# A change to a kernel

A Trainium2 kernel in raw Bass. Each change is traced through the code before it is run; then its result is given, and at the end why.

## The inputs

The reference program's inputs, by name, type and shape:

~~~text
x: float32 [32, 32, 512]
cond_128: float32 [32, 128]
fside_S_0: float32 [32]
L0_cond_weight: float32 [32, 8, 9]
L0_cond_c_weight: float32 [32, 128]
L0_ffn_w_gate: float32 [8, 170, 64]
L0_ffn_w_up: float32 [8, 170, 64]
L0_ffn_w_down: float32 [8, 64, 170]
L1_cond_W0: float32 [128, 128]
L1_cond_b0: float32 [128]
L1_cond_W1: float32 [128, 128]
L1_cond_b1: float32 [128]
L1_cond_W2: float32 [128, 8]
L1_cond_b2: float32 [8]
L1_cond_weight: float32 [8, 32, 32, 1]
L1_cond_bias_k: float32 [8, 32]
L1_ffn_gate_w: float32 [32, 512]
L1_ffn_expert_w: float32 [32, 512, 512]
L1_ffn_expert_b: float32 [32, 512]
~~~

## The kernel

This version passes the check below. Parts that the changes do not touch are left out, as marked.

~~~python
import concourse.bass as bass
from concourse import mybir
from contextlib import ExitStack
F32 = mybir.dt.float32
F32R = mybir.dt.float32r
BF16 = mybir.dt.bfloat16
I32 = mybir.dt.int32
U32 = mybir.dt.uint32
ALU = mybir.AluOpType
ACT = mybir.ActivationFunctionType
AX = mybir.AxisListType
P = 128
NB, CH, D = 32, 32, 512
TOK = NB * CH
NT = TOK // P
NPT = P // CH
R = D // P
TAPS = 9
QW = P + 2
OCT = 8
IN8, HID8, OUT8 = D // OCT, 170, D // OCT
OB = P // OCT
HC = -(-HID8 // OB)
HALF = TOK // 2
TPH = NT // 2
BW = HC * IN8
KC = 8
E = 32
DC = D // P
U = 8
NW = 2 * U
# ... lines 32 to 37 stand in the diff
PADROW = 1 << 20
NA, QUAD, PAIR = 16, P // 4, P // 2
# ... lines 40 to 66 left out
C_ONE = C_THR + CHUNKS
# ... lines 68 to 77 left out
def split(ap, group):
    out, at = [], 0
    for _, w in GROUPS[group]:
# ... lines 81 to 83 left out
def build_adaln_ffn(nc, a):
    ctx = ExitStack()
    with ctx:
# ... lines 87 to 95 left out
        def region(size):
            at = cur[0]
# ... lines 98 to 100 left out
        def put(name, shape, dt, at):
            return nc.alloc_sbuf_tensor_at(name, shape, dt, offset=at)
# ... lines 103 to 110 left out
            def put(self, name, shape, dt):
                n = 4 if dt != BF16 else 2
                for s in shape[1:]:
                    n *= s
                t = put(name, shape, dt, self.at)
                self.at += -(-n // 32) * 32
                assert self.at <= self.end, name
                return t
        MB = R * HC * P * 4
        YB = R * TOK * 4
        r_w = region(EARLY * DC * D * 4)
        r_m = region(2 * MB)
        mg = put("mg", [P, R, HC, P], F32R, r_m)
        mu = put("mu", [P, R, HC, P], F32R, r_m + MB)
        r_y = region(2 * YB)
        y0hi = put("y0hi", [P, R, TOK], F32R, r_y)
        y0lo = put("y0lo", [P, R, TOK], F32R, r_y + YB)
        r_h = region(2 * HC * HALF * 4)
        hhi = put("hhi", [P, HC, HALF], F32R, r_h)
        hlo = put("hlo", [P, HC, HALF], F32R, r_h + HC * HALF * 4)
        md = own("md", [P, HC, D], F32R)
        acc = own("acc", [P, NT, D], F32)
        r_t = region(4 * D * 4)
        stmp = put("stmp", [P, 2, D], F32, r_t)
        htmp = put("htmp", [P, 2, D], F32, r_t + 2 * D * 4)
        combT = put("combT", [P, 2, P], F32, r_t)
        r_yr = region(2 * D * 4)
# ... lines 138 to 154 stand in the diff
        perm, wrep, bkr = split(mix[:], "mix")
        perm = perm.bitcast(BF16).rearrange("p (k o) -> p k o", k=OCT)
# ... lines 157 to 162 stand in the diff
        yg = [ex.put(f"yg{i}", [P, D], F32) for i in range(FIRST)]
        xT = [ex.put(f"xT{i}", [P, DC, P], F32) for i in range(2)]
        res = [ex.put(f"res{i}", [P, D], F32) for i in range(U - 1)]
# ... lines 166 to 169 left out
        before = ex.put("before", [E, XMAX], F32)
# ... lines 171 to 177 left out
        parts = put("parts", [P, NT, 2, D], F32, r_w)
# ... lines 179 to 187 left out
        attx = own("attx", [P, NT, KC], F32)
        aggb = own("aggb", [P, NT], F32)
        small = own("small", [P, 46], F32)
        att, sm, wsc, thr, nthr, sud, gap_th, sidf, mx, keyc, cols = (
            small[:, at:at + w] for at, w in ((0, KC), (8, 4), (12, 3), (15, 3), (18, 3), (21, 1), (22, 2), (24, 2), (26, 8), (34, 1), (35, 8)))
        att, sm, keyc, cols = att[0:NB], sm[0:NB], keyc[0:E], cols[0:E]
# ... lines 194 to 204 left out
        at_rank_row = own("at_rank_row", [P, E], F32)
        at_rank, rank_row = at_rank_row[0:E], at_rank_row[:]
# ... lines 207 to 215 stand in the diff
        XT, RS = bank[0:2], bank[2:4]
        COMBT = (BT, BY)
        def logit_bank(j):
            return DN[0] if j == TPH - 1 else G[0]
        def position_bank(j):
            return DN[0] if j in (TPH - 2, TPH - 1) else (UU[0] if j < TPH else G[0])
        def sem(name):
            return ctx.enter_context(nc.semaphore(name))
# ... lines 224 to 241 stand in the diff
        y_mm, y_done, yt_mm, yt_done, lg_mm = (sem(s) for s in ("y_mm", "y_done", "yt_mm", "yt_done", "lg_mm"))
        y_stored = [sem(f"y_stored{i}") for i in range(2)]
        gap_done, th_done, choice_done, pos_mm, pos_done, slots_done, combt_done, eb_mm, acc2_done = (
            sem(s) for s in ("gap_done", "th_done", "choice_done", "pos_mm", "pos_done", "slots_done", "combt_done", "eb_mm", "acc2_done"))
        recs_out = sem("recs_out")
        combt_mm, amat_done = sem("combt_mm"), sem("amat_done")
        cnt_mm, more_done, incl_mm, before_done, list_mm, todo_done = (
            sem(s) for s in ("cnt_mm", "more_done", "incl_mm", "before_done", "list_mm", "todo_done"))
        recs_in = [sem(f"recs_in{g}") for g in range(len(RECS))]
        hist_mm, rank_done, order_mm, order_done, offset_done = (sem(s) for s in ("hist_mm", "rank_done", "order_mm", "order_done", "offset_done"))
        further_in = [sem(f"further_in{u}") for u in range(XU)]
        yg_in = [sem(f"yg_in{b}") for b in range(U)]
        res_out = [sem(f"res_out{b}") for b in range(U)]
        part_in = [sem(f"part_in{j}") for j in range(NT)]
        pool_steps = sem("pool_steps")
        xt_mm, xt_done, r_mm, res_done = (sem(s) for s in ("xt_mm", "xt_done", "r_mm", "res_done"))
# ... lines 258 to 264 stand in the diff
        ones = cf[:, C_ONE:C_ONE + P]
        def recs_group(t):
# ... lines 267 to 284 stand in the diff
            sp.dma_start(slots.rearrange("(c p e) w -> p c (e w)", p=P, e=E),
                         a["pads"].unsqueeze(1).to_broadcast([P, CHUNKS + 1, 4 * E])).then_inc(pads_in, 16)
            def load_w(r):
                b = buffer(r)
                e = sp.value_load(order[0:1, r:r + 1], min_val=0, max_val=E - 1)
                if r >= NA:
                    sp.wait_ge(w_in[b], 16)
                    sp.wait_ge(r_mm, released(b))
                sp.dma_start(wbuf[b][:], a["w"][bass.ds(e, 1)].rearrange("a p c d -> p (a c) d")).then_inc(w_in[b], 16)
            def load_recs(g):
                t0, t1 = RECS[g - 1] if g else 0, RECS[g]
                for p0, w, r, pos in TILES[t0]:
                    sp.dma_start(recs[p0:p0 + w, t0:t1], slots_v[pos:pos + w, r:r + t1 - t0]).then_inc(recs_in[g], 16)
            def store_y(j):
                sp.wait_ge(y_done, j + 1)
                sp.dma_start(y_tab[P * j:P * (j + 1)], yv[:, j % 2]).then_inc(y_stored[j % 2], 16)
# ... lines 301 to 306 stand in the diff
                        load_w(r)
                    sp.wait_ge(u_mm, 2 * HC)
                    sp.wait_ge(g_mm, 2 * HC)
                    sp.wait_ge(recs_out, 2 * TPH * 16)
# ... lines 311 to 328 left out
            with sp.If(bodies > 0):
                with sp.Fori(1, bodies + 1) as g:
                    for u in range(XU):
# ... lines 332 to 334 left out
                        sp.wait_ge(res_out[u], g * 16 + 16 * (len(range(u, TS, U)) - 1))
                        load_further(r, c, u)
                        sp.wait_ge(r_mm, g * XU + (TS + u - 2 * XU + 1))
                        sp.dma_start(wbuf[u][:], a["w"][bass.ds(e, 1)].rearrange("a p c d -> p (a c) d")).then_inc(w_in[u], 16)
            for b in range(U):
                static = len(range(b, TS, U))
                sp.wait_ge(res_out[b], bodies * 16 + 16 * static if b < XU else 16 * static)
            for j in range(NT):
# ... lines 343 to 348 stand in the diff
                pool.wait_ge(slots_done, j + 1)
                for k in range(2):
                    pool.indirect_dma_start(out=slots, out_offset=bass.IndirectOffsetOnAxis(ap=sid[:, j, k:k + 1], axis=0),
                                            in_=rec[:, j, k], in_offset=None).then_inc(recs_out, 16)
            last_early, last_token, last_row = pool.to_reg(HALF - 1), pool.to_reg(TOK - 1), pool.to_reg(2 * TOK - 1)
            def gather(n, b, slot, first=False):
# ... lines 355 to 398 left out
                        scatter(g * XU + (TS + u - XU), u, TS + u)
        @block.scalar
# ... lines 401 to 446 stand in the diff
                    act.wait_ge(h_done, n - 1)
                nc.scalar.activation(stmp[:, n % 2], G[n % 2][:], ACT.Silu, scale=wsc[:, 0:1]).then_inc(silu_done, 1)
            def hid_hi(n):
                act.wait_ge(h_done, n + 1)
                nc.scalar.activation(hhi[:, n % HC], htmp[:, n % 2], ACT.Copy).then_inc(hhi_done, 1)
            def y_evac(j):
                act.wait_ge(y_mm, j + 1)
                if j == 0:
                    act.wait_ge(y0lo_done, NT)
# ... lines 456 to 459 left out
            def yt_evac(j):
# ... lines 461 to 463 left out
                nc.scalar.activation(yT[:].rearrange("p c t -> p (c t)"), BT[:], ACT.Copy).then_inc(yt_done, 1)
            def combt_evac(half):
                act.wait_ge(combt_mm, half + 1)
                if half == 0:
                    act.wait_ge(hlo_done, 2 * HC)
                nc.scalar.activation(combT[:, half], COMBT[half][:, 0:P], ACT.Copy).then_inc(combt_done, 1)
# ... lines 470 to 484 stand in the diff
                        if c == 1:
                            yt_evac(TPH - 1)
# ... lines 487 to 526 left out
        def _(dve):
            chain = [0]
            def link(*results):
                for ins in results:
# ... lines 531 to 562 stand in the diff
                nc.vector.tensor_tensor(bd[:, t].rearrange("p (b o) -> p b o", b=NPT),
# ... lines 564 to 604 stand in the diff
                if n >= 2:
                    dve.wait_ge(hhi_done, n - 1)
                    dve.wait_ge(hlo_done, n - 1)
                nc.vector.tensor_tensor(htmp[:, n % 2], UU[n % 2][:], stmp[:, n % 2], ALU.mult).then_inc(h_done, 1)
            def hid_lo(n):
                dve.wait_ge(hhi_done, n + 1)
                nc.vector.tensor_tensor(hlo[:, n % HC], htmp[:, n % 2], hhi[:, n % HC].bitcast(F32), ALU.subtract).then_inc(hlo_done, 1)
# ... lines 612 to 671 left out
            for half in range(2):
                for c in range(HC):
                    n = half * HC + c
                    if half == 1:
# ... lines 676 to 687 left out
                        if c == 7:
                            place(1)
# ... lines 690 to 700 stand in the diff
                    if t >= 2:
                        choose(j - 2)
# ... lines 703 to 758 left out
            link(nc.vector.tensor_scalar(junk[0:1, 0:XMAX // XU], cf[0:1, C_IO:C_IO + XMAX:XU], lst[:, 4 * XMAX:4 * XMAX + 1], 0.0, ALU.is_lt, ALU.add,
                                         accum_out=lg[0:1, 0:1]))
# ... lines 761 to 772 left out
            for j in range(NT):
                dve.wait_ge(part_in[j], 16)
                link(nc.vector.tensor_tensor(acc[:, j], acc[:, j], parts[:, j, 0], ALU.add))
                nc.vector.tensor_tensor(acc[:, j], acc[:, j], parts[:, j, 1], ALU.add).then_inc(sum_done, 1)
# ... lines 777 to 869 stand in the diff
                    pe.wait_ge(y_done, j)
                mm(BY[:], bd[:, j], acc[:, j], start=True, stop=True).then_inc(y_mm, 1)
# ... lines 872 to 898 left out
            def bias(half):
# ... lines 900 to 918 left out
            def across(t, n, b, half_, bank_):
# ... lines 920 to 957 left out
            def down(j):
# ... lines 959 to 970 left out
                for c in range(HC):
# ... lines 972 to 974 left out
                    for part, h in enumerate((hhi, hlo)):
                        v = mm(DN[j % 2][:], h[:, c, P * t:P * (t + 1)], md[:, c], start=(c == 0 and part == 0), stop=(c == HC - 1 and part == 1))
                    if c == HC - 1:
                        v.then_inc(d_mm, 1)
# ... lines 979 to 999 stand in the diff
            positions(NT - 2)
# ... lines 1001 to 1061 left out
def layouts(i):
# ... lines 1063 to 1068 left out
    xp = np.zeros((4, R, per, NB, QW), f)
# ... lines 1070 to 1075 left out
    wc = np.zeros((R, per, 3, 4, R, per), f)
# ... lines 1077 to 1082 left out
    out["wc"] = np.tile(wc.reshape(CH, 3, P), (4, 1, 1))
# ... lines 1084 to 1089 left out
    base = np.zeros((P, 3, BW), f)
# ... lines 1091 to 1099 left out
    o["b01"] = np.stack([i["L1_cond_b0"], i["L1_cond_b1"]], 1)
    o["w0"], o["w1"], o["w2"] = i["L1_cond_W0"], i["L1_cond_W1"], i["L1_cond_W2"]
    o["wrep"] = np.tile(i["L1_cond_weight"][..., 0].transpose(2, 1, 0), (NPT, 1, 1))
    o["bkr"] = np.tile(i["L1_cond_bias_k"].T, (NPT, 1))
    o["gwt"] = i["L1_ffn_gate_w"].T.reshape(DC, P, E).transpose(1, 0, 2)
    out["w"] = i["L1_ffn_expert_w"].reshape(E, D, DC, P).transpose(0, 3, 2, 1)
# ... lines 1106 to 1114 stand in the diff
    for n in range(1, OCT):
        S[0, n, n] = S[n, 0, n] = 1
        S[n, n, 0] = -1
# ... lines 1118 to 1121 left out
    perm = np.zeros((OCT, OB, OCT, OCT, OB), f)
# ... lines 1123 to 1145 left out
    for group, parts in GROUPS.items():
# ... lines 1147 to 1163 left out
~~~

## The check

Each version is built for the chip and then run in the instruction-level simulator with its race detector on. The run must end, and the outputs must be finite and agree with the reference within bounds. A version can fail by a data race, a semaphore race, a deadlock, NaN or inf, wrong values, a read of memory that it has not written, or a refusal by the build. The simulator fills memory that was never written with NaN and refuses most reads of bytes that still belong to an earlier tile. The race detector takes semaphore waits and drains, with what follows from them, as order. Queue order serves between TensorE's matmuls and transposes, except in the row-tile case below; on another engine it does not order a compute instruction's write after an earlier compute instruction's read, whatever the distance. It also counts as data races, when nothing orders them, two engines on one PSUM bank and 32-partition quadrant, reads included; two matmuls from different row tiles of one tiling mode into one bank and quadrant; and two Pool instructions in which different Q7 cores both read or both write the same 16 partitions, the cores being counted from each operand's start partition. A wait on an engine's compute instruction covers its earlier compute instructions. Most reads of SBUF or PSUM bytes last written under another tensor's name are refused, padding included.

## Change 1, to the kernel above

~~~diff
--- before.py
+++ after.py
@@ -32,6 +32,9 @@
 EARLY, MIDDLE, SOON = 3, 9, 12
 LAG = 5
 XU = 2
+FILLS = 10
+CUT = 6
+FIRST_TILES = (2, 3, 0, 1, 4, 5, 6, 7)
 CHUNKS = TOK // P
 XMAX = 32
 assert 2 * TOK // P + E // 2 <= XMAX
@@ -138,17 +141,18 @@
         yv = put("yv", [P, 2, D], F32, r_yr)
         yT = own("yT", [P, DC, P], F32)
         su = Cursor(r_h, 2 * HC * HALF * 4)
-        xp = su.put("xp", [P, NB, QW], F32)
-        base = su.put("base", [P, 3, BW], F32)
-        wc = su.put("wc", [P, 3, P], F32)
+        xp_first = su.put("xp_first", [P, NB // 2, QW], F32)
         nets = su.put("nets", [P, NETS], F32)
-        cbt = su.put("cbt", [P, NB], F32)
-        sel = su.put("sel", [NB, NT, P], F32)
+        sel = su.put("sel", [NB, P + NT * KC], F32)
+        att_by_tile = su.put("att_by_tile", [NB, NT, KC], F32)
+        att_raw = su.put("att_raw", [NB, KC], F32)
         cond, cwt, w0s, w1s, w2s, b01, rows = split(nets[:], "nets")
         h1, h2 = (su.put(n, [P, NB], F32) for n in ("h1", "h2"))
         asum = su.put("asum", [P, 3], F32)
+        base = put("base", [P, 3, BW], F32, r_h + 2 * HC * HALF * 4 - 3 * BW * 4)
+        assert su.at <= r_h + 2 * HC * HALF * 4 - 3 * BW * 4
         low = put("low", [P, BW], F32, r_t)
-        mag = put("mag", [P, BW], F32, r_t + 2 * D * 4)
+        fill = put("fill", [P, 512], BF16, r_t + 2 * D * 4)
         sw = Cursor(r_w, EARLY * DC * D * 4)
         tern = sw.put("tern", [P, 3, BW], BF16)
         mix = sw.put("mix", [P, MIX], F32)
@@ -157,6 +161,12 @@
         wrep = wrep.rearrange("p (o k) -> p o k", k=KC)
         prod = sw.put("prod", [P, CH, KC], F32)
         aggt = sw.put("aggt", [P, CH], F32)
+        wc = sw.put("wc", [P, 3, P], F32)
+        xp_second = sw.put("xp_second", [P, NB // 2, QW], F32)
+        xps = (xp_first, xp_second)
+        mag = sw.put("mag", [P, BW], F32)
+        low_rest = sw.put("low_rest", [P, BW], F32)
+        cbt = sw.put("cbt", [P, NB], F32)
         convs = put("convs", [P, 2, NPT, P], F32, r_yr)
         ex = Cursor(r_w, EARLY * DC * D * 4 + 2 * MB + 2 * YB)
         wbuf = [ex.put(f"wbuf{b}", [P, DC, D], F32) for b in range(MIDDLE)]
@@ -207,9 +217,12 @@
         below = own("below", [E, E], F32)
         order = own("order", [1, E], I32)
         bank = [ctx.enter_context(nc.psum_tensor(f"bank{i}", [P, 512], F32)) for i in range(8)]
-        CONV = bank[0:2]
-        PG, PU = bank[2:4], bank[5:7]
+        CONV = bank
+        ACROSS = {2: bank[4], 3: bank[7], 0: bank[5], 1: bank[6], 4: bank[4], 5: bank[5], 6: bank[6], 7: bank[7]}
+        PG, PU = bank[5:7], bank[2:4]
         PD = (bank[4], bank[7])
+        NETS_BANK, SCALE_BANK = bank[4], bank[7]
+        SCALES = (SCALE_BANK[:, NB:NB + 1], SCALE_BANK[:, NB + 1:NB + 2], NETS_BANK[:, 0:1])
         G, UU, DN = bank[0:2], bank[2:4], bank[5:7]
         BY, BT = bank[4], bank[7]
         EBB = DN + [BT, BY]
@@ -224,18 +237,21 @@
         wc_in, cf_in, nets_in, mix_in, sel_in, kept_in, eb_in = (
             sem(s) for s in ("wc_in", "cf_in", "nets_in", "mix_in", "sel_in", "kept_in", "eb_in"))
         base_in = [sem(f"base_in{m}") for m in range(3)]
-        XPG = (0, 1, 2, 4, 8)
-        xp_in = [sem(f"xp_in{g}") for g in range(len(XPG) - 1)]
+        xp_in = [sem(f"xp_in{half}") for half in range(2)]
+        perm_in = sem("perm_in")
+        fill_set, cbt_done = sem("fill_set"), sem("cbt_done")
         acc_in = sem("acc_in")
         pads_in = sem("pads_in")
         w_in = [sem(f"w_in{b}") for b in range(NW)]
         dve_chain = sem("dve_chain")
         ctx_mm = sem("ctx_mm")
         h1_mm, h1_done, h2_mm, h2_done = (sem(s) for s in ("h1_mm", "h1_done", "h2_mm", "h2_done"))
-        att_mm, att_max, att_exp, att_done = (sem(s) for s in ("att_mm", "att_max", "att_exp", "att_done"))
+        att_mm, att_out, att_max, att_exp, att_done = (sem(s) for s in ("att_mm", "att_out", "att_max", "att_exp", "att_done"))
         attx_mm, attx_done, mix_done = (sem(s) for s in ("attx_mm", "attx_done", "mix_done"))
-        asum_done, scale_mm, thr_done, tern_done = (sem(s) for s in ("asum_done", "scale_mm", "thr_done", "tern_done"))
-        pg_mm, pg_done, pu_mm, pu_done, pd_mm, pd_done = (sem(s) for s in ("pg_mm", "pg_done", "pu_mm", "pu_done", "pd_mm", "pd_done"))
+        asum_done, scale_mm, thr_done, tern_done, low_done, tern_rest = (
+            sem(s) for s in ("asum_done", "scale_mm", "thr_done", "tern_done", "low_done", "tern_rest"))
+        pg_mm, pg_done, pu_mm, pd_mm = (sem(s) for s in ("pg_mm", "pg_done", "pu_mm", "pd_mm"))
+        pu_even, pu_odd, pu_rest, pd_low, pd_high = (sem(s) for s in ("pu_even", "pu_odd", "pu_rest", "pd_low", "pd_high"))
         conv_mm, convs_done, across_mm, y0hi_done, y0lo_done = (sem(s) for s in ("conv_mm", "convs_done", "across_mm", "y0hi_done", "y0lo_done"))
         g_mm, u_mm, silu_done, h_done, hhi_done, hlo_done = (sem(s) for s in ("g_mm", "u_mm", "silu_done", "h_done", "hhi_done", "hlo_done"))
         d_mm, acc_done = sem("d_mm"), sem("acc_done")
@@ -258,7 +274,12 @@
         sum_done, out_done = sem("sum_done"), sem("out_done")
         def by_token(y0, g):
             return y0[:, :, P * g:P * (g + 1)].rearrange("p r (m o) -> p r m o", o=CH // 4)
-        from_across = BT[:].rearrange("p (m r o) -> p r m o", r=R, o=CH // 4)
+        def from_across(t):
+            return ACROSS[t][:].rearrange("p (m r o) -> p r m o", r=R, o=CH // 4)
+        def chunks(c0, c1):
+            return lambda of: of.rearrange("p (r c o) -> p r c o", r=R, o=OB)[:, :, c0:c1]
+        def in_bank(b, c0, c1):
+            return b[:, 0:R * (c1 - c0) * OB].rearrange("p (r c o) -> p r c o", r=R, o=OB)
         ident = cf[:, C_ID:C_ID + P]
         iota = cf[:, C_IO:C_IO + E]
         bmask = cf[:, C_MK:C_MK + NPT]
@@ -267,18 +288,27 @@
             g = next(i for i, end in enumerate(RECS) if t < end)
             return recs_in[g], 16 * len(TILES[t])
         block = ctx.enter_context(nc.Block())
-        BESIDE_TABLES = {0: ("across", 1), 2: ("across", 2), 3: ("conv", 2), 4: ("across", 3), 6: ("across", 4), 7: ("conv", 3),
-                         8: ("across", 5), 10: ("across", 6), 12: ("across", 7)}
+        MIXED = {4: (0,), 5: (1,), 6: (2, 3), 7: (4,), 9: (5,), 10: (6, 7)}
+        def beside(c):
+            first, second = [], []
+            if c < 4:
+                first += [("gate", 2 * c), ("up", 2 * c)]
+                second += [("gate", 2 * c + 1), ("up", 2 * c + 1)]
+            if 2 <= c < 6:
+                first += [("down", 2 * c - 4)]
+                second += [("down", 2 * c - 3)]
+            return first, second
         @block.sync
         def _(sp):
+            sp.dma_start(base[:, 0], a["base"][:, 0]).then_inc(base_in[0], 16)
+            sp.dma_start(mix[:, 0:OCT * P // 2], a["mix"][:, 0:OCT * P // 2]).then_inc(perm_in, 16)
             sp.dma_start(wc[:], a["wc"]).then_inc(wc_in, 16)
-            for n, (g0, g1) in enumerate(zip(XPG, XPG[1:])):
-                sp.dma_start(xp[:, NPT * g0:NPT * g1], a["xp"][:, NPT * g0:NPT * g1]).then_inc(xp_in[n], 16)
-                if n == 0:
-                    for m in range(3):
-                        sp.dma_start(base[:, m], a["base"][:, m]).then_inc(base_in[m], 16)
-                    sp.dma_start(mix[:], a["mix"]).then_inc(mix_in, 16)
+            sp.dma_start(xp_first[:], a["xp"][:, 0:NB // 2]).then_inc(xp_in[0], 16)
+            for m in range(1, 3):
+                sp.dma_start(base[:, m], a["base"][:, m]).then_inc(base_in[m], 16)
             sp.dma_start(sel[:], a["sel"]).then_inc(sel_in, 16)
+            sp.dma_start(mix[:, OCT * P // 2:], a["mix"][:, OCT * P // 2:]).then_inc(mix_in, 16)
+            sp.dma_start(xp_second[:], a["xp"][:, NB // 2:]).then_inc(xp_in[1], 16)
             sp.dma_start(kept[:], a["kept"]).then_inc(kept_in, 16)
             sp.dma_start(eb[:], a["eb"]).then_inc(eb_in, 16)
             sp.dma_start(acc[:], a["x"].rearrange("(j p) d -> p j d", p=P)).then_inc(acc_in, 16)
@@ -301,6 +331,7 @@
             for j in range(NT):
                 if j == TPH:
                     sp.wait_ge(pd_mm, OCT)
+                    sp.wait_ge(conv_mm, 2)
                     sp.wait_ge(mix_done, NT)
                     sp.wait_ge(order_done, 1)
                     for r in range(EARLY):
@@ -343,6 +374,18 @@
                 sp.dma_start(parts[:, j], r_tab_v[:, j]).then_inc(part_in[j], 16)
         @block.gpsimd
         def _(pool):
+            def quantize_rest(i, m, c0, c1):
+                pool.wait_ge(thr_done, m + 1)
+                if i:
+                    pool.wait_ge(tern_rest, i)
+                of = chunks(c0, c1) if m < 2 else (lambda whole: whole)
+                nc.gpsimd.tensor_scalar(of(low_rest[:]), of(base[:, m]), nthr[:, m:m + 1], None, ALU.is_lt).then_inc(low_done, 1)
+                nc.gpsimd.tensor_scalar(of(tern[:, m]), of(base[:, m]), thr[:, m:m + 1], None, ALU.is_gt).then_inc(low_done, 1)
+                pool.wait_ge(low_done, 2 * i + 2)
+                nc.gpsimd.tensor_tensor(of(tern[:, m]), of(tern[:, m]), of(low_rest[:]), ALU.subtract).then_inc(tern_rest, 1)
+            quantize_rest(0, 0, CUT, HC)
+            quantize_rest(1, 1, CUT, HC)
+            quantize_rest(2, 2, 0, HC)
             pool.wait_ge(pads_in, 16)
             pool.wait_ge(kept_in, 16)
             def keep_record(j):
@@ -401,46 +444,39 @@
         def _(act):
             act.dma_start(nets[:], a["nets"]).then_inc(nets_in, 16)
             act.dma_start(cf[:], a["cf"]).then_inc(cf_in, 16)
-            for m in range(3):
-                act.wait_ge(base_in[m], 16)
-                if m:
-                    act.wait_ge(asum_done, m)
-                nc.scalar.activation(mag[:], base[:, m], ACT.Abs, accum_out=asum[:, m:m + 1]).then_inc(asum_done, 1)
-            def conv_hi(g):
-                act.wait_ge(across_mm, g + 1)
-                nc.scalar.activation(by_token(y0hi, g), from_across, ACT.Copy).then_inc(y0hi_done, 1)
+            def conv_hi(i):
+                act.wait_ge(across_mm, i + 1)
+                nc.scalar.activation(by_token(y0hi, FIRST_TILES[i]), from_across(FIRST_TILES[i]), ACT.Copy).then_inc(y0hi_done, 1)
             for hm, bcol, h, hd in ((h1_mm, 0, h1, h1_done), (h2_mm, 1, h2, h2_done)):
                 act.wait_ge(hm, 1)
-                nc.scalar.activation(h[:], BY[:, NB * bcol:NB * (bcol + 1)], ACT.Gelu, bias=b01[:, bcol:bcol + 1]).then_inc(hd, 1)
-                if bcol == 0:
-                    conv_hi(0)
+                nc.scalar.activation(h[:], NETS_BANK[:, NB * bcol:NB * (bcol + 1)], ACT.Gelu, bias=b01[:, bcol:bcol + 1]).then_inc(hd, 1)
+            act.wait_ge(att_mm, 1)
+            nc.scalar.activation(att_raw[:], NETS_BANK[0:NB, 64:64 + KC], ACT.Copy).then_inc(att_out, 1)
+            def gate_table(k):
+                act.wait_ge(pg_mm, k + 1)
+                nc.scalar.activation(mg[:, :, 0:CUT, OB * k:OB * (k + 1)], in_bank(PG[k % 2], 0, CUT), ACT.Copy).then_inc(pg_done, 1)
+            def gate_rest(k):
+                act.wait_ge(pg_mm, OCT + k + 1)
+                nc.scalar.activation(mg[:, :, CUT:HC, OB * k:OB * (k + 1)], in_bank(PG[0], CUT, HC), ACT.Copy).then_inc(pg_done, 1)
             def up_table(k):
                 act.wait_ge(pu_mm, k + 1)
-                nc.scalar.activation(mu[:, 2:4, :, OB * k:OB * (k + 1)],
-                                     PU[1][:, 0:BW // 2].rearrange("p (r c o) -> p r c o", r=2, o=OB), ACT.Copy).then_inc(pu_done, 1)
-            def gate_table(k):
-                act.wait_ge(pg_mm, k + 1)
-                for h_ in range(2):
-                    v = nc.scalar.activation(mg[:, 2 * h_:2 * h_ + 2, :, OB * k:OB * (k + 1)],
-                                             PG[h_][:, 0:BW // 2].rearrange("p (r c o) -> p r c o", r=2, o=OB), ACT.Copy)
-                v.then_inc(pg_done, 1)
-            def down_table(k):
+                nc.scalar.activation(mu[:, :, 0:CUT, OB * k:OB * (k + 1)], in_bank(PU[0], 0, CUT), ACT.Copy).then_inc(pu_even, 1)
+            def down_low(k):
                 act.wait_ge(pd_mm, k + 1)
-                for h_, (c0, c1) in enumerate(((0, 6), (6, HC))):
-                    v = nc.scalar.activation(md[:, c0:c1, OUT8 * k:OUT8 * (k + 1)],
-                                             PD[h_][:, 0:(c1 - c0) * OUT8].rearrange("p (c o) -> p c o", o=OUT8), ACT.Copy)
-                v.then_inc(pd_done, 1)
-            for g in range(NT):
-                gate_table(g)
-                if g + 1 < NT:
-                    conv_hi(g + 1)
-                up_table(g)
-                if g == 1:
-                    act.wait_ge(att_max, 1)
-                    nc.scalar.activation(att, BY[0:NB, 64:64 + KC], ACT.Exp, bias=sm[:, 1:2], accum_out=sm[:, 2:3]).then_inc(att_exp, 1)
-                if g == 4:
-                    act.wait_ge(attx_mm, 1)
-                    nc.scalar.activation(attx[:].rearrange("p g k -> p (g k)"), BY[:, P:P + NT * KC], ACT.Copy).then_inc(attx_done, 1)
+                nc.scalar.activation(md[:, 0:CUT, OUT8 * k:OUT8 * (k + 1)],
+                                     PD[0][:, 0:CUT * OUT8].rearrange("p (c o) -> p c o", o=OUT8), ACT.Copy).then_inc(pd_low, 1)
+            for k in range(OCT):
+                gate_table(k)
+            conv_hi(0)
+            up_table(0)
+            conv_hi(1)
+            up_table(2)
+            conv_hi(2)
+            conv_hi(3)
+            up_table(4)
+            up_table(6)
+            act.wait_ge(att_max, 1)
+            nc.scalar.activation(att, att_raw[:], ACT.Exp, bias=sm[:, 1:2], accum_out=sm[:, 2:3]).then_inc(att_exp, 1)
             def silu(n):
                 act.wait_ge(g_mm, n + 1)
                 if n >= 2:
@@ -470,15 +506,26 @@
             def weight_tanh(j):
                 act.wait_ge(gap_done, j + 1)
                 nc.scalar.activation(th, gap, ACT.Tanh, scale=0.5).then_inc(th_done, 1)
-            act.wait_ge(tern_done, 3)
+            act.wait_ge(tern_done, 2)
             for half in range(2):
                 for c in range(HC):
                     n = half * HC + c
-                    if half == 0 and 1 <= c <= OCT:
-                        down_table(c - 1)
-                    silu(n)
                     if c >= 1:
                         hid_hi(n - 1)
+                    silu(n)
+                    if half == 0:
+                        if c == 0:
+                            act.wait_ge(attx_mm, 1)
+                            nc.scalar.activation(attx[:].rearrange("p g k -> p (g k)"), SCALE_BANK[:, 0:NT * KC], ACT.Copy).then_inc(attx_done, 1)
+                        for part in beside(c):
+                            for kind, k in part:
+                                if kind == "gate":
+                                    gate_rest(k)
+                                if kind == "down":
+                                    down_low(k)
+                        if c in (7, 8):
+                            conv_hi(2 * c - 10)
+                            conv_hi(2 * c - 9)
                     if half == 1:
                         if c == 0:
                             y_evac(TPH - 1)
@@ -531,32 +578,45 @@
                     chain[0] += 1
                     ins.then_inc(dve_chain, 1)
                 dve.wait_ge(dve_chain, chain[0])
-            dve.wait_ge(cf_in, 16)
-            dve.wait_ge(ctx_mm, 1)
-            link(nc.vector.tensor_copy(cbt[:], PU[1][:, 0:NB]))
-            def scales(m0, m1):
-                dve.wait_ge(scale_mm, min(m0 + 1, 2))
-                link(nc.vector.tensor_scalar(wsc[:, m0:m1], PU[0][:, m0:m1], 1.0 / (OCT * HID8 * IN8), None, ALU.mult))
+            nc.vector.memset(fill[:], 1.0).then_inc(fill_set, 1)
+            def magnitudes(m):
+                dve.wait_ge(base_in[m], 16)
+                if m:
+                    dve.wait_ge(asum_done, m)
+                nc.vector.scalar_tensor_tensor(mag[:], base[:, m], -1.0, base[:, m], ALU.mult, ALU.max, accum_out=asum[:, m:m + 1]).then_inc(asum_done, 1)
+            def scales(m):
+                dve.wait_ge(scale_mm, m + 1)
+                link(nc.vector.tensor_scalar(wsc[:, m:m + 1], SCALES[m], 1.0 / (OCT * HID8 * IN8), None, ALU.mult))
+                link(nc.vector.tensor_scalar(thr[:, m:m + 1], wsc[:, m:m + 1], 0.5, None, ALU.mult),
+                     nc.vector.tensor_scalar(nthr[:, m:m + 1], wsc[:, m:m + 1], -0.5, None, ALU.mult))
                 nc.vector.engine_nop().then_inc(thr_done, 1)
-                link(nc.vector.tensor_scalar(thr[:, m0:m1], wsc[:, m0:m1], 0.5, None, ALU.mult),
-                     nc.vector.tensor_scalar(nthr[:, m0:m1], wsc[:, m0:m1], -0.5, None, ALU.mult))
-            def quantize(m):
-                link(nc.vector.tensor_scalar(low[:], base[:, m], nthr[:, m:m + 1], None, ALU.is_lt))
-                nc.vector.scalar_tensor_tensor(tern[:, m], base[:, m], thr[:, m:m + 1], low[:], ALU.is_gt, ALU.subtract).then_inc(tern_done, 1)
-                dve.wait_ge(tern_done, m + 1)
-            def conv_evac(g):
-                dve.wait_ge(conv_mm, g // 2 + 1)
-                if g >= 2:
-                    dve.wait_ge(across_mm, g - 1)
-                nc.vector.tensor_tensor(convs[:, g % 2], CONV[g % 2][:].rearrange("p (n q) -> p n q", n=NPT),
+            def quantize_first(m):
+                of = chunks(0, CUT)
+                if m:
+                    dve.wait_ge(tern_done, m)
+                link(nc.vector.tensor_scalar(of(low[:]), of(base[:, m]), nthr[:, m:m + 1], None, ALU.is_lt))
+                nc.vector.scalar_tensor_tensor(of(tern[:, m]), of(base[:, m]), thr[:, m:m + 1], of(low[:]), ALU.is_gt, ALU.subtract).then_inc(tern_done, 1)
+            def conv_evac(i):
+                g = FIRST_TILES[i]
+                dve.wait_ge(conv_mm, g // TPH + 1)
+                if i >= 2:
+                    dve.wait_ge(across_mm, i - 1)
+                nc.vector.tensor_tensor(convs[:, i % 2], CONV[g][:].rearrange("p (n q) -> p n q", n=NPT),
                                         cbt[:, NPT * g:NPT * (g + 1)].unsqueeze(2).to_broadcast([P, NPT, P]), ALU.add).then_inc(convs_done, 1)
-            def conv_lo(g):
-                dve.wait_ge(y0hi_done, g + 1)
-                nc.vector.tensor_tensor(by_token(y0lo, g), from_across, by_token(y0hi, g).bitcast(F32), ALU.subtract).then_inc(y0lo_done, 1)
+            def conv_lo(i):
+                g = FIRST_TILES[i]
+                dve.wait_ge(y0hi_done, i + 1)
+                nc.vector.tensor_tensor(by_token(y0lo, g), from_across(g), by_token(y0hi, g).bitcast(F32), ALU.subtract).then_inc(y0lo_done, 1)
             def up_table(k):
                 dve.wait_ge(pu_mm, k + 1)
-                nc.vector.tensor_copy(mu[:, 0:2, :, OB * k:OB * (k + 1)],
-                                      PU[0][:, 0:BW // 2].rearrange("p (r c o) -> p r c o", r=2, o=OB)).then_inc(pu_done, 1)
+                nc.vector.tensor_copy(mu[:, :, 0:CUT, OB * k:OB * (k + 1)], in_bank(PU[1], 0, CUT)).then_inc(pu_odd, 1)
+            def up_rest(k):
+                dve.wait_ge(pu_mm, OCT + k + 1)
+                nc.vector.tensor_copy(mu[:, :, CUT:HC, OB * k:OB * (k + 1)], in_bank(PG[1], CUT, HC)).then_inc(pu_rest, 1)
+            def down_high(k):
+                dve.wait_ge(pd_mm, k + 1)
+                nc.vector.tensor_copy(md[:, CUT:HC, OUT8 * k:OUT8 * (k + 1)],
+                                      PD[1][:, 0:(HC - CUT) * OUT8].rearrange("p (c o) -> p c o", o=OUT8)).then_inc(pd_high, 1)
             def mixed_kernel(t):
                 link(nc.vector.tensor_tensor(prod[:], wrep, attx[:, t].unsqueeze(1).to_broadcast([P, CH, KC]), ALU.mult))
                 link(nc.vector.tensor_reduce(aggt[:], prod[:], AX.X, ALU.add))
@@ -564,41 +624,36 @@
                                         aggt[:].unsqueeze(1).to_broadcast([P, NPT, CH]),
                                         bmask.unsqueeze(2).to_broadcast([P, NPT, CH]), ALU.mult).then_inc(mix_done, 1)
                 dve.wait_ge(mix_done, t + 1)
-            scales(0, 1)
-            quantize(0)
+            magnitudes(0)
+            scales(0)
+            quantize_first(0)
+            dve.wait_ge(ctx_mm, 1)
+            nc.vector.tensor_copy(cbt[:], SCALE_BANK[:, 0:NB]).then_inc(cbt_done, 1)
+            dve.wait_ge(cbt_done, 1)
+            magnitudes(1)
+            scales(1)
             conv_evac(0)
-            conv_evac(1)
-            scales(1, 3)
+            quantize_first(1)
+            for i in range(1, TPH):
+                conv_evac(i)
+            for k in range(1, OCT, 2):
+                up_table(k)
+            for i in range(TPH):
+                conv_lo(i)
+            dve.wait_ge(att_out, 1)
+            link(nc.vector.reduce_max(sm[:, 0:1], att_raw[:], axis=AX.X))
+            nc.vector.tensor_scalar(sm[:, 1:2], sm[:, 0:1], -1.0, None, ALU.mult).then_inc(att_max, 1)
+            magnitudes(2)
+            dve.wait_ge(att_exp, 1)
+            dve.wait_ge(sel_in, 16)
+            link(nc.vector.reciprocal(sm[:, 3:4], sm[:, 2:3]))
+            link(nc.vector.tensor_scalar(att, att, sm[:, 3:4], None, ALU.mult))
+            nc.vector.tensor_tensor(att_by_tile[:], att.unsqueeze(1).to_broadcast([NB, NT, KC]),
+                                    sel[:, P:].rearrange("n (t k) -> n t k", k=KC), ALU.mult).then_inc(att_done, 1)
+            scales(2)
             nc.vector.tensor_tensor(sud, wsc[:, 1:2], wsc[:, 2:3], ALU.mult).then_inc(dve_chain, 1)
             chain[0] += 1
-            quantize(1)
-            conv_evac(2)
-            conv_lo(0)
-            for g in range(NT):
-                if g in (2, 4):
-                    conv_evac(g + 2)
-                up_table(g)
-                if g == 0:
-                    conv_evac(3)
-                if g + 1 < NT:
-                    conv_lo(g + 1)
-                if g == 0:
-                    quantize(2)
-                if g in (2, 4):
-                    conv_evac(g + 3)
-                if g == 1:
-                    dve.wait_ge(att_mm, 1)
-                    link(nc.vector.reduce_max(sm[:, 0:1], BY[0:NB, 64:64 + KC], axis=AX.X))
-                    nc.vector.tensor_scalar(sm[:, 1:2], sm[:, 0:1], -1.0, None, ALU.mult).then_inc(att_max, 1)
-                if g == 2:
-                    dve.wait_ge(att_exp, 1)
-                    link(nc.vector.reciprocal(sm[:, 3:4], sm[:, 2:3]))
-                    nc.vector.tensor_scalar(att, att, sm[:, 3:4], None, ALU.mult).then_inc(att_done, 1)
-                if g == NT - 1:
-                    dve.wait_ge(attx_done, 1)
-                    dve.wait_ge(mix_in, 16)
-                    link(nc.vector.tensor_tensor(prod[:, 0:NT, :], attx[:], bkr.unsqueeze(1).to_broadcast([P, NT, KC]), ALU.mult))
-                    link(nc.vector.tensor_reduce(aggb[:], prod[:, 0:NT, :], AX.X, ALU.add))
+            dve.wait_ge(cf_in, 16)
             def hidden(n):
                 dve.wait_ge(silu_done, n + 1)
                 dve.wait_ge(u_mm, n + 1)
@@ -690,11 +745,40 @@
                             place(2)
                         if c == 8:
                             place(3)
-                    hidden(n)
-                    if c >= 1:
-                        hid_lo(n - 1)
-                    if half == 0 and 1 <= c <= NT:
-                        mixed_kernel(c - 1)
+                    if half == 0:
+                        first, second = beside(c)
+                        if c == 1:
+                            dve.wait_ge(attx_done, 1)
+                            dve.wait_ge(mix_in, 16)
+                            link(nc.vector.tensor_tensor(prod[:, 0:NT, :], attx[:], bkr.unsqueeze(1).to_broadcast([P, NT, KC]), ALU.mult))
+                            link(nc.vector.tensor_reduce(aggb[:], prod[:, 0:NT, :], AX.X, ALU.add))
+                        if c in (7, 8):
+                            conv_evac(2 * c - 10)
+                            conv_evac(2 * c - 9)
+                        if c == 7:
+                            dve.wait_ge(tern_rest, 3)
+                        if c >= 1:
+                            hid_lo(n - 1)
+                        for kind, k in first:
+                            if kind == "up":
+                                up_rest(k)
+                            if kind == "down":
+                                down_high(k)
+                        hidden(n)
+                        for kind, k in second:
+                            if kind == "up":
+                                up_rest(k)
+                            if kind == "down":
+                                down_high(k)
+                        if c in (8, 9):
+                            conv_lo(2 * c - 12)
+                            conv_lo(2 * c - 11)
+                        for t in MIXED.get(c, ()):
+                            mixed_kernel(t)
+                    else:
+                        hidden(n)
+                        if c >= 1:
+                            hid_lo(n - 1)
                 hid_lo(half * HC + HC - 1)
                 for t in range(TPH):
                     j = half * TPH + t
@@ -777,93 +861,148 @@
         @block.tensor
         def _(pe):
             mm = nc.tensor.matmul
-            def conv(i, shifts):
-                if 0 in shifts:
-                    if 2 * i in XPG:
-                        pe.wait_ge(xp_in[XPG.index(2 * i)], 16)
-                    if i == 0:
-                        pe.wait_ge(xp_in[XPG.index(1)], 16)
-                    if i >= 1:
-                        pe.wait_ge(convs_done, 2 * i)
+            def conv(half, shifts):
                 for s in shifts:
                     for g in range(4):
-                        for t in (2 * i, 2 * i + 1):
+                        for t in range(TPH):
                             at = CH * ((g + t) % 4)
-                            v = mm(CONV[t % 2][CH * g:CH * (g + 1)].rearrange("p (n q) -> p n q", n=NPT), wc[at:at + CH, s, CH * g:CH * (g + 1)],
-                                   xp[at:at + CH, NPT * t:NPT * (t + 1), s:s + P], start=(s == 0), stop=(s == 2))
+                            v = mm(CONV[TPH * half + t][CH * g:CH * (g + 1)].rearrange("p (n q) -> p n q", n=NPT),
+                                   wc[at:at + CH, s, CH * g:CH * (g + 1)], xps[half][at:at + CH, NPT * t:NPT * (t + 1), s:s + P],
+                                   start=(s == 0), stop=(s == 2))
                 if 2 in shifts:
                     v.then_inc(conv_mm, 1)
-            def across_conv(g):
-                pe.wait_ge(convs_done, g + 1)
-                if g >= 1:
-                    pe.wait_ge(y0lo_done, g)
+            def across_conv(i):
+                pe.wait_ge(convs_done, i + 1)
                 for b in range(NPT):
-                    v = nc.tensor.transpose(BT[:, P * b:P * (b + 1)], convs[:, g % 2, b], ident)
+                    v = nc.tensor.transpose(ACROSS[FIRST_TILES[i]][:, P * b:P * (b + 1)], convs[:, i % 2, b], ident)
                 v.then_inc(across_mm, 1)
-            def table(k, m, banks, made, used):
-                if k >= 1:
-                    pe.wait_ge(used, 2 * k if m == 1 else k)
-                cut = BW // 2 if m < 2 else 6 * OUT8
-                for h_, (c0, c1) in enumerate(((0, cut), (cut, BW))):
-                    v = mm(banks[h_][:, 0:c1 - c0], perm[:, k], tern[:, m, c0:c1], start=True, stop=True)
-                v.then_inc(made, 1)
-            pe.wait_ge(wc_in, 16)
-            def scale(m0, m1):
-                pe.wait_ge(asum_done, m1)
-                mm(PU[0][:, m0:m1], ones, asum[:, m0:m1], start=True, stop=True).then_inc(scale_mm, 1)
-            conv(0, (0,))
+            def scale(m):
+                pe.wait_ge(asum_done, m + 1)
+                if m == 1:
+                    pe.wait_ge(cbt_done, 1)
+                mm(SCALES[m], ones, asum[:, m:m + 1], start=True, stop=True).then_inc(scale_mm, 1)
+            def gate_table(k):
+                if k == 0:
+                    pe.wait_ge(tern_done, 1)
+                    pe.wait_ge(perm_in, 16)
+                if k >= 2:
+                    pe.wait_ge(pg_done, k - 1)
+                mm(in_bank(PG[k % 2], 0, CUT), perm[:, k], chunks(0, CUT)(tern[:, 0]), start=True, stop=True).then_inc(pg_mm, 1)
+            def up_table(k):
+                if k == 0:
+                    pe.wait_ge(tern_done, 2)
+                if k >= 2:
+                    pe.wait_ge((pu_even, pu_odd)[k % 2], k // 2)
+                mm(in_bank(PU[k % 2], 0, CUT), perm[:, k], chunks(0, CUT)(tern[:, 1]), start=True, stop=True).then_inc(pu_mm, 1)
+            def gate_rest(k):
+                if k == 0:
+                    pe.wait_ge(tern_rest, 1)
+                else:
+                    pe.wait_ge(pg_done, OCT + k)
+                mm(in_bank(PG[0], CUT, HC), perm[:, k], chunks(CUT, HC)(tern[:, 0]), start=True, stop=True).then_inc(pg_mm, 1)
+            def up_rest(k):
+                if k == 0:
+                    pe.wait_ge(tern_rest, 2)
+                else:
+                    pe.wait_ge(pu_rest, k)
+                mm(in_bank(PG[1], CUT, HC), perm[:, k], chunks(CUT, HC)(tern[:, 1]), start=True, stop=True).then_inc(pu_mm, 1)
+            def down_table(k):
+                if k == 0:
+                    pe.wait_ge(attx_done, 1)
+                    pe.wait_ge(tern_rest, 3)
+                else:
+                    pe.wait_ge(pd_low, k)
+                    pe.wait_ge(pd_high, k)
+                for bank_, c0, c1 in ((PD[0], 0, CUT), (PD[1], CUT, HC)):
+                    v = mm(bank_[:, 0:(c1 - c0) * OUT8], perm[:, k], tern[:, 2, c0 * OUT8:c1 * OUT8], start=True, stop=True)
+                v.then_inc(pd_mm, 1)
+            pe.wait_ge(fill_set, 1)
+            for _ in range(FILLS):
+                mm(bank[0][:], fill[:, 0:P], fill[:], start=True, stop=True)
             pe.wait_ge(nets_in, 16)
             pe.wait_ge(cf_in, 16)
-            mm(PU[1][:, 0:NB], cwt, cond, start=True, stop=False)
-            mm(PU[1][:, 0:NB], rows[0:1, 0:P], ones[0:1, 0:NB], start=False, stop=True).then_inc(ctx_mm, 1)
-            mm(BY[:, 0:NB], w0s, cond, start=True, stop=True).then_inc(h1_mm, 1)
+            mm(SCALE_BANK[:, 0:NB], cwt, cond, start=True, stop=False)
+            mm(SCALE_BANK[:, 0:NB], rows[0:1, 0:P], ones[0:1, 0:NB], start=False, stop=True).then_inc(ctx_mm, 1)
+            mm(NETS_BANK[:, 0:NB], w0s, cond, start=True, stop=True).then_inc(h1_mm, 1)
+            scale(0)
+            pe.wait_ge(h1_done, 1)
+            mm(NETS_BANK[:, NB:2 * NB], w1s, h1[:], start=True, stop=True).then_inc(h2_mm, 1)
+            pe.wait_ge(h2_done, 1)
+            mm(NETS_BANK[0:NB, 64:64 + KC], h2[:], w2s, start=True, stop=False)
+            mm(NETS_BANK[0:NB, 64:64 + KC], ones[0:1, 0:NB], rows[0:1, P:P + KC], start=False, stop=True).then_inc(att_mm, 1)
+            gate_table(0)
+            gate_table(1)
+            pe.wait_ge(wc_in, 16)
+            pe.wait_ge(xp_in[0], 16)
+            conv(0, (0,))
+            gate_table(2)
             conv(0, (1,))
-            scale(0, 1)
+            gate_table(3)
             conv(0, (2,))
-            pe.wait_ge(thr_done, 1)
-            scale(1, 3)
-            pe.wait_ge(h1_done, 1)
-            mm(BY[:, NB:2 * NB], w1s, h1[:], start=True, stop=True).then_inc(h2_mm, 1)
+            scale(1)
+            for k in range(4, OCT):
+                gate_table(k)
+            pe.wait_ge(att_out, 1)
             across_conv(0)
-            conv(1, range(3))
-            pe.wait_ge(mix_in, 16)
-            for g in range(OCT):
-                for m, banks, made, used in ((0, PG, pg_mm, pg_done), (1, PU, pu_mm, pu_done)):
-                    if g == 0:
-                        pe.wait_ge(tern_done, m + 1)
-                    table(g, m, banks, made, used)
-                    kind, t = BESIDE_TABLES.get(2 * g + m, (None, 0))
-                    if kind == "across":
-                        across_conv(t)
-                    elif kind == "conv":
-                        conv(t, range(3))
-                if g == 0:
-                    pe.wait_ge(h2_done, 1)
-                    mm(BY[0:NB, 64:64 + KC], h2[:], w2s, start=True, stop=False)
-                    mm(BY[0:NB, 64:64 + KC], ones[0:1, 0:NB], rows[0:1, P:P + KC], start=False, stop=True).then_inc(att_mm, 1)
-                if g == 3:
-                    pe.wait_ge(sel_in, 16)
-                    pe.wait_ge(att_done, 1)
-                    for t in range(NT):
-                        v = mm(BY[:, P + KC * t:P + KC * (t + 1)], sel[:, t], att, start=True, stop=True)
-                    v.then_inc(attx_mm, 1)
+            pe.wait_ge(thr_done, 2)
+            across_conv(1)
             pe.wait_ge(pg_done, OCT)
-            pe.wait_ge(pu_done, 2 * OCT)
+            across_conv(2)
+            up_table(0)
+            up_table(1)
+            across_conv(3)
+            up_table(2)
+            up_table(3)
+            def products(bank_, tab, n, half, parts):
+                for r in range(R):
+                    for part in parts:
+                        v = mm(bank_[:], tab[:, r, n % HC], (y0hi, y0lo)[part][:, r, HALF * half:HALF * (half + 1)],
+                               start=(r == 0 and part == 0), stop=(r == R - 1 and part == 1))
+                return v
+            def tables_beside(part):
+                for kind, k in part:
+                    if kind == "gate":
+                        gate_rest(k)
+                    if kind == "up":
+                        up_rest(k)
+                    if kind == "down":
+                        down_table(k)
+            def first_chunks():
+                pe.wait_ge(convs_done, TPH)
+                pe.wait_ge(y0hi_done, TPH)
+                products(G[0], mg, 0, 0, (0,))
+                up_table(4)
+                up_table(5)
+                products(G[1], mg, 1, 0, (0,))
+                up_table(6)
+                up_table(7)
+                pe.wait_ge(pu_even, OCT // 2)
+                pe.wait_ge(pu_odd, OCT // 2)
+                products(UU[0], mu, 0, 0, (0,))
+                products(UU[1], mu, 1, 0, (0,))
+                pe.wait_ge(y0lo_done, TPH)
+                for n in range(2):
+                    first, second = beside(n)
+                    products(G[n], mg, n, 0, (1,)).then_inc(g_mm, 1)
+                    if n == 0:
+                        scale(2)
+                        pe.wait_ge(att_done, 1)
+                        mm(SCALE_BANK[:, 0:NT * KC], sel[:, 0:P], att_by_tile[:].rearrange("n t k -> n (t k)"), start=True, stop=True).then_inc(attx_mm, 1)
+                    tables_beside(first)
+                    products(UU[n], mu, n, 0, (1,)).then_inc(u_mm, 1)
+                    tables_beside(second)
             def hidden(n, half):
-                c = n % HC
-                if n < 2:
-                    pe.wait_ge(convs_done, NT - 1 + n)
-                if n % HC == 0:
-                    pe.wait_ge(y0hi_done, (half + 1) * TPH)
-                    pe.wait_ge(y0lo_done, (half + 1) * TPH)
-                for banks, tab, used, made in ((G, mg, silu_done, g_mm), (UU, mu, h_done, u_mm)):
-                    if n >= 2:
-                        pe.wait_ge(used, n - 1)
-                    for r in range(R):
-                        for part, y in enumerate((y0hi, y0lo)):
-                            v = mm(banks[n % 2][:], tab[:, r, c], y[:, r, HALF * half:HALF * (half + 1)],
-                                   start=(r == 0 and part == 0), stop=(r == R - 1 and part == 1))
-                    v.then_inc(made, 1)
+                first, second = beside(n) if half == 0 else ((), ())
+                if n == HC:
+                    pe.wait_ge(y0hi_done, NT)
+                    pe.wait_ge(y0lo_done, NT)
+                if n == CUT:
+                    pe.wait_ge(pg_done, 2 * OCT)
+                    pe.wait_ge(pu_rest, OCT)
+                for banks, tab, used, made, part in ((G, mg, silu_done, g_mm, first), (UU, mu, h_done, u_mm, second)):
+                    pe.wait_ge(used, n - 1)
+                    products(banks[n % 2], tab, n, half, (0, 1)).then_inc(made, 1)
+                    tables_beside(part)
             def y(j):
                 pe.wait_ge(acc_done, j + 1)
                 if j >= 1:
@@ -979,21 +1118,23 @@
                     if c in steps:
                         step, tile = steps[c]
                         step(tile)
+            first_chunks()
             for half in range(2):
-                for c in range(HC):
+                for c in range(0 if half else 2, HC):
                     if half == 1 and c == 1:
                         pe.wait_ge(amat_done, TPH - 1)
                     hidden(half * HC + c, half)
-                    if half == 0 and c < OCT:
-                        if c == 0:
-                            pe.wait_ge(attx_done, 1)
-                            pe.wait_ge(y0lo_done, NT)
-                            pe.wait_ge(tern_done, 3)
-                        table(c, 2, PD, pd_mm, pd_done)
+                    if half == 0 and c == 6:
+                        pe.wait_ge(pd_low, OCT)
+                        pe.wait_ge(pd_high, OCT)
+                        pe.wait_ge(xp_in[1], 16)
+                        conv(1, range(3))
+                    if half == 0 and c in (7, 8):
+                        across_conv(2 * c - 10)
+                        across_conv(2 * c - 9)
                     if half == 1 and c in beside_hidden:
                         for step, tile in beside_hidden[c]:
                             step(tile)
-                pe.wait_ge(pd_done, OCT)
                 for t in range(TPH):
                     down(half * TPH + t)
             product(0, 0, 1)
@@ -1106,9 +1247,10 @@
     out["eb"] = np.tile(i["L1_ffn_expert_b"], (TPH, 1))
     def bf16_bits(v):
         return (np.ascontiguousarray(v).view(np.uint32) >> 16).astype(np.uint16).reshape(P, -1).view(f)
-    sel = np.zeros((NB, NT, P), f)
+    sel = np.zeros((NB, P + NT * KC), f)
     for b in range(NB):
-        sel[b, b // NPT, b % NPT * CH:(b % NPT + 1) * CH] = 1
+        sel[b, b % NPT * CH:(b % NPT + 1) * CH] = 1
+        sel[b, P + b // NPT * KC:P + (b // NPT + 1) * KC] = 1
     out["sel"] = sel
     S = np.zeros((OCT, OCT, OCT), f)
     S[0, 0, 0] = 1
~~~

### Trace

1. Hunks in order.
 - Constants: FILLS, CUT=6, FIRST_TILES.
 - SBUF: `xp` becomes `xp_first` (r_h) and `xp_second` (r_w). `sel` is reshaped; `att_by_tile`, `att_raw` are new. `base` moves to the end of r_h; `wc`, `mag`, `low_rest`, `cbt` go to r_w; `fill` lies under `htmp`.
 - PSUM: `CONV` is all eight banks. ACROSS sends tiles 2,3,0,1 to banks 4,7,5,6 and tiles 4..7 to banks 4..7. PG is 5,6; PU is 2,3; PD is 4,7.
 - Semaphores: `pu_done` and `pd_done` are split; `perm_in`, `low_done`, `tern_rest`, `att_out`, `cbt_done` and others are new.
 - SP: load order, and `conv_mm` 2 before the early weights.
 - Pool: `quantize_rest`.
 - ACT, DVE, PE: reordered; the second conv half moves beside hidden chunks 6..8, and `pe.wait_ge(pd_done, OCT)` before `down` is removed.
 - Host: `sel` layout.

2. Space in r_w. The region is 3·4·512·4 = 24576 B. With HC=11 and BW=704: tern 4224, mix about 3104 (512+256+8 words), prod 1024, aggt 128, wc 1536, xp_second 16·130·4 = 8320, mag 2816, low_rest 2816, cbt 128. The sum is 24096 B, so it fits by 480 B, given that MIX has no large padding.

3. Does `base` collide with hlo? r_h is 45056 B and base starts at 36608, which is 14080 B into hlo, inside chunk 6. `hid_lo(6)` runs at c=7 behind `dve.wait_ge(tern_rest, 3)`, after Pool's last base read. The hhi chunks cover xp_first, sel and asum. `hid_hi(0)` follows ACT's `attx_mm` wait, and PE issues scale(2) and the sel matmul by then. Both hold.

4. Early weights over r_w. xp_second is covered by `conv_mm` 2, and tern and low_rest by `pd_mm` 8 (PE waited `tern_rest` 3). cbt is last read by conv_evac(7) at DVE c=8, before mixed_kernel(7) at c=10, so `mix_done` 8 covers it.

5. Nets in banks 4 and 7. scale(0) writes bank 7 after ctx_mm, with no DVE read yet; DVE reads after `scale_mm` 1, and scale(1) waits `cbt_done`. across_conv(1) into bank 7 waits `thr_done` 2, raised after the scales(1) read. across_conv(0) into bank 4 waits `att_out`. These are ordered.

6. Is conv row-tile safe? Bank t, quadrant g always takes row tile (g+t)%4 for all three shifts. In bank 2, g=0 uses row 64 each time. One row tile per bank and quadrant.

7. Tables. Gate k=2 writes bank 5 after `pg_done` 1, and k=7 after 6. Up k=0 writes bank 2 after across_conv(0) waited `convs_done` 1, so CONV[2] is read out; k=1 writes bank 3 after `convs_done` 2. Up k=6 waits `pu_even` 3 and k=7 waits `pu_odd` 3. across_conv(2) into bank 5 waits `pg_done` 8. Good.

8. Deadlock in the first phase? PE waits `y0hi_done` 4 before up 4. ACT needs only up 0 and up 2 before conv_hi(3), both issued. conv_evac(3) needs `across_mm` 2, issued. DVE up 5 and 7 come after those products, and conv_lo(0..3) then gives `y0lo_done` 4. scales(2) needs scale(2), which needs asum 3, raised before it. The chain advances.

9. Leftovers beside hidden chunks. At n=0, gate_rest(0) writes bank 5 after `y0lo_done` 4; gate_rest(1) waits `pg_done` 9, made at ACT c=0. up_rest(1) waits `pu_rest` 1, which DVE makes before hidden(0). down_table(0) waits `attx_done` and `tern_rest` 3, so banks 4 and 7 are free. At n=5, down 6 waits `pd_low` 6 and `pd_high` 6, both from earlier trips. No cycle appears.

10. Second conv. At c=6 PE has waited `pg_done` 16, `pu_rest` 8, `pd_low` 8 and `pd_high` 8, so banks 4..7 are clear. across_conv(5) writes bank 5 after `convs_done` 6. ACT conv_hi(5) reads it at c=7, and DVE conv_lo(5) reads it at c=8, after hidden(8), by `conv_lo(2 * c - 11)`.

11. Who reuses bank 5 next? `DN = bank[5:7]`, and down(0) writes DN[0]=bank 5 with `start=(c == 0 and part == 0)`. Is conv_lo(5) ordered before it? PE's last printed waits are in hidden(10): `pe.wait_ge(used, n - 1)`, so `silu_done` 9 and `h_done` 9. `silu_done` 9 is silu(8), after ACT's conv_hi(5). `h_done` 9 is hidden(8), and conv_lo(5) comes after that on DVE. across_conv(7) waited `convs_done` 8, raised before hidden(8). `pe.wait_ge(y0lo_done, NT)` stands only at n == HC, after the four downs. The old code had it at c=0 of half 0; that one is gone.

12. Could down's own waits close it? Lines 959 to 970 and 972 to 974 are left out. The h operands require waits on hhi_done and hlo_done. If taken chunk by chunk, c=0 needs only hlo_done 1, from hid_lo(0) at DVE c=1, far before conv_lo(5). If all eleven are awaited first, conv_lo(5) is covered. down(1) into bank 6 comes after all of down(0)'s chunks, so either form covers it. The bank 5 ordering thus rests on unseen lines, and no printed line supplies it. The Trainium skill's PSUM page says that PE writes meeting a VectorE read in one bank and quadrant raise a collision, so this would be a true fault.

13. Banks 4 and 7 after conv_lo(4) and conv_lo(7): y(0) waits `acc_done` 1, a result of down(0), so they are ordered.

14. Pool legality: SBUF operands only, self-waits through `low_done` and `tern_rest`, and for m 0 and 1 chunks CUT..HC disjoint from DVE's. Values: `sel[b,p]` times the masked att gives att[4t+p//32], as before. The abs by mult -1 then max is right if accum_out sums, which the page text does not settle. k-split products keep one start and one stop per bank.

15. Weighing. Everything printed closes except the first down matmul into bank 5 against DVE's conv_lo(5) read, with no printed wait from the one to the other. The secondary doubt is the accumulator's operation in `magnitudes`. The forecast is a PSUM bank race at down(0), with some chance that an unseen full wait closes it.

Verdict before the run: it fails with a data race (chance of passing: 42 in 100).

### Result

The version failed with a data race.

~~~text
PsumBankConflict: PSUM bank conflict (core 0): PE WRITE(bank5) and the earlier DVE READ(bank5) both use PSUM bank 5, partitions 0-31, and nothing orders them: the earlier instruction is DVE instruction #95 and engine PE is only synchronized with DVE instructions through #93.
Prior Instruction I-1776 : DVE TensorTensor wait:S[y0hi_done]>=6 out=[dt.float32r@y0lo_52_set+640:[[4096, 128], [1024, 4], [1, 128]]] in=[dt.float32@bank5_set:[[512, 128], [8, 4], [32, 16], [1, 8]], dt.float32@y0hi_51_set+640:[[4096, 128], [1024, 4], [1, 128]]] op=AluOpType.subtract  update:S[y0lo_done]++1
Current Instruction I-2836 :  PE Matmult wait:S[hlo_done]>=1 out=[dt.float32@bank5_set:[[512, 128], [1, 512]]] in=[dt.float32r@md_55_set:[[5632, 128], [1, 512]], dt.float32r@hhi_53_set:[[5632, 128], [1, 128]]] start_tensor_calc=True stop_tensor_calc=False tile_size=(128, 128) tile_position=(0, 0) 
~~~

## Trying a fix

Steps 10 to 12 found this fault. The DVE read, #95, waiting `y0hi_done` 6 at `y0lo` offset 640, is conv_lo(5); PE's write of bank5, waiting `hlo_done` 1, is down(0). PE's DVE coverage, #93, matches hidden(8). Before the downs, PE must wait for the remaining conv_lo reads.

~~~diff
--- before.py
+++ after.py
@@ -1136,4 +1136,5 @@
                         for step, tile in beside_hidden[c]:
                             step(tile)
+                pe.wait_ge(y0lo_done, NT)
                 for t in range(TPH):
                     down(half * TPH + t)
~~~

A count of NT on `y0lo_done` covers every conv_lo read of banks 4 to 7, and through `y0hi_done` every conv_hi read. Its producers need only transposes that PE issues at c=7 and c=8 and hidden chunks already issued, so no cycle arises; in the second half the wait is already met. The remaining risk is a later ordering fault or the accumulator's operation in `magnitudes`, which the stopped run did not settle. Chance of passing: 77 in 100.

The patched version passed the check.

The run confirms that the `y0lo_done` wait orders the downs after the residual reads; on a chip it was not run. It cures the fault. Bank 5 needs a count of 6, so down(0) gives up overlap with conv_lo(6) and conv_lo(7). The waits at `n == HC` become redundant and could go. The forecast's "need only" is too narrow: among others, DVE also has `dve.wait_ge(tern_rest, 3)`, raised by Pool, in front. PE has already waited for that count in `down_table(0)`, so it closes no cycle.

## Why change 1 failed

The deciding rule is the check's: two engines on one PSUM bank and quadrant need an order, reads included. The Trainium skill's PSUM page adds that a TensorE write meeting a VectorE read there is an unarbitrated hardware error. On a chip that error could arise when the two overlap, or the residual could read overwritten data (not run).

The earlier kernel ran every across transpose in bank 7, used bank 5 for `PU[0]` and waited `pe.wait_ge(pu_done, 2 * OCT)`.

The trace in hindsight. The forecast before the run was right. Step 11 decided it and holds. Step 12 rested on left-out lines of `down` and left two forms open; the `hlo_done>=1` in the message settles it for the chunk-by-chunk form at c=0. The doubt in step 14 about the accumulator in `magnitudes` is settled for the simulator by the patched version, which keeps those lines. The closing of bank 6 in step 12 was run only with the new wait in place; that the chunk waits alone would do is likely, not run.

To carry over. When a change spreads a stage over more PSUM banks, take each bank's last reader on every engine and find the wait by which the next TensorE writer covers it; when a wait moves to a later trip, check the writes that now come before it.
